# Reassignment of PSUM banks for the value products and the output and probability transposes in a pipelined attention kernel, with matching moves in the PE, ScalarE and VectorE step order

A Trainium2 kernel in raw Bass, reviewed for correctness before it was run.

## The reference

~~~python
import numpy as np
import jax
import jax.numpy as jnp
def _softmax(x, axis=-1):
    return jax.nn.softmax(x, axis=axis)
def _gelu(x):
    return jax.nn.gelu(x, approximate=True)
def _silu(x):
    return jax.nn.silu(x)
def _sigmoid(x):
    return jax.nn.sigmoid(x)
def _layernorm(x, axis=-1, eps=1e-05):
    m = jnp.mean(x, axis=axis, keepdims=True)
    v = jnp.var(x, axis=axis, keepdims=True)
    return (x - m) / jnp.sqrt(v + eps)
def _scatter_add(tgt, idx, src, axis=0):
    return tgt.at[idx].add(src)
def _segment_sum(src, seg, n):
    return jax.ops.segment_sum(src, seg, n)
kernel_name = 'mk_seq_postln_d1_jaxref_r8_a3535d'
def setup_inputs(seed: int=0):
    np.random.seed(seed)
    _w = jnp.asarray
    def _L0_attn_setup():
        import jax, jax.numpy as jnp
        import numpy as np
        H = 16
        D = 128
        M = 16
        ROPE = 64
        THETA = 10000.0
        WIN = 64
        CAP = 50.0
        G = 4
        HID = 256
        QC = 64
        INTER = 256
        def rope_cache(t):
            inv = 1.0 / THETA ** (jnp.arange(0, ROPE, 2, dtype=jnp.float32) / ROPE)
            ang = jnp.arange(t, dtype=jnp.float32)[:, None] * inv[None, :]
            return (jnp.cos(ang), jnp.sin(ang))
        def apply_partial_rope(x, cos, sin):
            x1 = x[..., :ROPE // 2]
            x2 = x[..., ROPE // 2:ROPE]
            rest = x[..., ROPE:]
            return jnp.concatenate([x1 * cos - x2 * sin, x1 * sin + x2 * cos, rest], axis=-1)
        def rmsnorm(x, w, eps=1e-06):
            return x * jax.lax.rsqrt(jnp.mean(x * x, axis=-1, keepdims=True) + eps) * w
        def attend(scores, mask, sink, v, sub):
            b, h, t, _ = scores.shape
            logits = jnp.where(mask, scores, jnp.float32(-1e+30))
            sink_col = jnp.broadcast_to(sink[None, :, None, None], (b, h, t, 1))
            probs = jax.nn.softmax(jnp.concatenate([logits, sink_col], axis=-1), axis=-1)[..., :-1]
            return jnp.einsum(sub, probs, v)
        key = jax.random.key(seed)
        ks = jax.random.split(key, 12)
        s = 0.02
        return {'h': jax.random.normal(ks[0], (2, 256, HID), dtype=jnp.float32), 'Wq_c': jax.random.normal(ks[1], (HID, QC), dtype=jnp.float32) * s, 'Wq_up': jax.random.normal(ks[2], (QC, H * D), dtype=jnp.float32) * s, 'Wk': jax.random.normal(ks[3], (HID, D), dtype=jnp.float32) * s, 'Wv': jax.random.normal(ks[4], (HID, D), dtype=jnp.float32) * s, 'W_comp': jax.random.normal(ks[5], (M * HID, D), dtype=jnp.float32) * s, 'q_norm_w': jnp.ones((D,), dtype=jnp.float32), 'k_norm_w': jnp.ones((D,), dtype=jnp.float32), 'sink': jnp.zeros((H,), dtype=jnp.float32), 'Wg': jax.random.normal(ks[6], (G, H // G * D, INTER), dtype=jnp.float32) * s, 'Wo': jax.random.normal(ks[7], (G * INTER, HID), dtype=jnp.float32) * s}
    _L0_attn_in = _L0_attn_setup()
    def _L0_ffn_setup():
        import jax, jax.numpy as jnp
        import numpy as np
        B, S, D_IN, D_OUT = (4, 256, 256, 256)
        EPS = 1e-10
        key = jax.random.key(seed)
        kx, kw, kb = jax.random.split(key, 3)
        x = jax.random.normal(kx, (B, S, D_IN), dtype=jnp.float32)
        weight = jax.random.normal(kw, (D_OUT, D_IN), dtype=jnp.float32) * 0.02
        bias = jax.random.normal(kb, (D_OUT,), dtype=jnp.float32) * 0.02
        return {'x': x, 'weight': weight, 'bias': bias}
    _L0_ffn_in = _L0_ffn_setup()
    _d = {'L0_attn_h': _L0_attn_in['h'], 'L0_attn_Wq_c': _L0_attn_in['Wq_c'], 'L0_attn_Wq_up': _L0_attn_in['Wq_up'], 'L0_attn_Wk': _L0_attn_in['Wk'], 'L0_attn_Wv': _L0_attn_in['Wv'], 'L0_attn_W_comp': _L0_attn_in['W_comp'], 'L0_attn_q_norm_w': _L0_attn_in['q_norm_w'], 'L0_attn_k_norm_w': _L0_attn_in['k_norm_w'], 'L0_attn_sink': _L0_attn_in['sink'], 'L0_attn_Wg': _L0_attn_in['Wg'], 'L0_attn_Wo': _L0_attn_in['Wo'], 'L0_ffn_weight': _L0_ffn_in['weight'], 'L0_ffn_bias': _L0_ffn_in['bias']}
    _x0 = _d['L0_attn_h']
    _d['L0_attn_h'] = jax.random.normal(jax.random.fold_in(jax.random.key(seed), 1), (2, 1024, 256), dtype=_x0.dtype)
    del _x0
    return _d
def reference(L0_attn_h, L0_attn_Wq_c, L0_attn_Wq_up, L0_attn_Wk, L0_attn_Wv, L0_attn_W_comp, L0_attn_q_norm_w, L0_attn_k_norm_w, L0_attn_sink, L0_attn_Wg, L0_attn_Wo, L0_ffn_weight, L0_ffn_bias):
    def _L0_attn_ref(h, Wq_c, Wq_up, Wk, Wv, W_comp, q_norm_w, k_norm_w, sink, Wg, Wo):
        import jax, jax.numpy as jnp
        import numpy as np
        H = 16
        D = 128
        M = 16
        ROPE = 64
        THETA = 10000.0
        WIN = 64
        CAP = 50.0
        G = 4
        HID = 256
        QC = 64
        INTER = 256
        def rope_cache(t):
            inv = 1.0 / THETA ** (jnp.arange(0, ROPE, 2, dtype=jnp.float32) / ROPE)
            ang = jnp.arange(t, dtype=jnp.float32)[:, None] * inv[None, :]
            return (jnp.cos(ang), jnp.sin(ang))
        def apply_partial_rope(x, cos, sin):
            x1 = x[..., :ROPE // 2]
            x2 = x[..., ROPE // 2:ROPE]
            rest = x[..., ROPE:]
            return jnp.concatenate([x1 * cos - x2 * sin, x1 * sin + x2 * cos, rest], axis=-1)
        def rmsnorm(x, w, eps=1e-06):
            return x * jax.lax.rsqrt(jnp.mean(x * x, axis=-1, keepdims=True) + eps) * w
        def attend(scores, mask, sink, v, sub):
            b, h, t, _ = scores.shape
            logits = jnp.where(mask, scores, jnp.float32(-1e+30))
            sink_col = jnp.broadcast_to(sink[None, :, None, None], (b, h, t, 1))
            probs = jax.nn.softmax(jnp.concatenate([logits, sink_col], axis=-1), axis=-1)[..., :-1]
            return jnp.einsum(sub, probs, v)
        b, t, _ = h.shape
        cos, sin = rope_cache(t)
        q = (h @ Wq_c @ Wq_up).reshape(b, t, H, D).transpose(0, 2, 1, 3)
        q = rmsnorm(apply_partial_rope(q, cos, sin), q_norm_w)
        k_sw = rmsnorm(apply_partial_rope(h @ Wk, cos, sin), k_norm_w)
        v_sw = h @ Wv
        nb = t // M
        ck = rmsnorm(h.reshape(b, nb, M * HID) @ W_comp, k_norm_w)
        scale = 1.0 / jnp.sqrt(jnp.float32(D))
        pos = jnp.arange(t)
        blk_end = jnp.arange(nb) * M + (M - 1)
        valid = blk_end[None, :] < pos[:, None]
        c_scores = jnp.einsum('bhtd,bnd->bhtn', q, ck) * scale
        c_out = attend(c_scores, valid[None, None], sink, ck, 'bhtn,bnd->bhtd')
        sw_scores = jnp.einsum('bhtd,bsd->bhts', q, k_sw) * scale
        sw_scores = CAP * jnp.tanh(sw_scores / CAP)
        sw_mask = (pos[None, :] <= pos[:, None]) & (pos[:, None] - pos[None, :] < WIN)
        sw_out = attend(sw_scores, sw_mask[None, None], sink, v_sw, 'bhts,bsd->bhtd')
        ao = (c_out + sw_out).transpose(0, 2, 1, 3).reshape(b, t, G, H // G * D)
        inter = jnp.einsum('btgf,gfi->btgi', ao, Wg)
        return inter.reshape(b, t, G * INTER) @ Wo
    def _L0_ffn_ref(x, weight, bias):
        import jax, jax.numpy as jnp
        import numpy as np
        B, S, D_IN, D_OUT = (4, 256, 256, 256)
        EPS = 1e-10
        scale = jnp.mean(jnp.abs(weight))
        w_t = jnp.clip(jnp.round(weight / (scale + EPS)), -1.0, 1.0)
        w_ste = weight + jax.lax.stop_gradient(w_t * scale - weight)
        return jnp.einsum('bsi,oi->bso', x, w_ste) + bias
    x = L0_attn_h
    x = _layernorm(x + _L0_attn_ref(x, L0_attn_Wq_c, L0_attn_Wq_up, L0_attn_Wk, L0_attn_Wv, L0_attn_W_comp, L0_attn_q_norm_w, L0_attn_k_norm_w, L0_attn_sink, L0_attn_Wg, L0_attn_Wo), axis=-1)
    x = _layernorm(x + _L0_ffn_ref(x, L0_ffn_weight, L0_ffn_bias), axis=-1)
    return x
_drawn_inputs = setup_inputs
def setup_inputs(seed=0):
    import zlib
    import numpy as np
    out = dict(_drawn_inputs(seed))
    spreads = {'L0_attn_q_norm_w': (1.0, 0.6), 'L0_attn_k_norm_w': (1.0, 0.6), 'L0_attn_sink': (0.0, 2.0)}
    factors = {'L0_attn_Wk': 3.495, 'L0_attn_Wv': 2.779, 'L0_ffn_bias': 2.848}
    for name, (base, spread) in spreads.items():
        noise = np.random.default_rng([zlib.crc32(name.encode()), seed]).standard_normal(out[name].shape)
        drawn = base * np.exp(spread * noise) if base else spread * noise
        out[name] = jnp.asarray(drawn.astype(out[name].dtype))
    for name, factor in factors.items():
        out[name] = (out[name] * factor).astype(out[name].dtype)
    return out
~~~

## The kernel before

This version passed the check below.

Parts that the change does not touch are left out, as marked.

~~~python
from contextlib import ExitStack
import concourse.bass as bass
import numpy as np
from concourse import mybir
BATCH, SEQ, HID = 2, 1024, 256
HEADS, D, QC = 16, 128, 64
BLK, WIN = 16, 64
ROPE = 64
GROUPS, INTER = 4, 256
CAP = 50.0
P = 128
NT = BATCH * SEQ // P
TPB = SEQ // P
NBLK = SEQ // BLK
PAIRS = HEADS // 2
KC = HID // P
VW = D + 1
VS = D + 2
SPAN = WIN + SEQ
SCALE = float(D) ** -0.5
TAB = 2 * ROPE
MASKED = -1e30
# ... lines 23 to 37 left out
def build(nc, h, wqc, wqup, wk, wv, wcomp, qnw, knw, sink, wg, wo, fw, fb, rope_t, block_t, window_t, out):
    f32, bf16, i32 = mybir.dt.float32, mybir.dt.bfloat16, mybir.dt.int32
    f32r, f16 = mybir.dt.float32r, mybir.dt.float16
    ALU, ACT, AX = mybir.AluOpType, mybir.ActivationFunctionType, mybir.AxisListType
# ... lines 42 to 45 left out
    with ctx:
        def sb(name, shape, dt=f32):
            return ctx.enter_context(nc.sbuf_tensor(name, shape, dt))
        def sem(name):
            return ctx.enter_context(nc.semaphore(name))
        H = sb("H", [P, NT, HID])
# ... lines 52 to 59 left out
        V = sb("V", [P, 2 * NT, VS])
# ... lines 61 to 63 left out
        CW = sb("CW", [P, BATCH, PAIRS, HID])
# ... lines 65 to 79 left out
        K = room_K[:, :].rearrange("p (t d) -> p t d", d=D)
# ... lines 81 to 92 left out
        E = part(room_comp, 0, "p (c a q) -> p c a q", c=2, q=WIN)
# ... lines 94 to 110 left out
        PS = ctx.enter_context(nc.psum_tensor("PS", [P, 8 * 512], f32))
        def bank(b, n=1):
            return PS[:, 512 * b:512 * (b + n)]
        s_h = [sem(f"s_h{g}") for g in range(4)]
# ... lines 115 to 132 left out
        def qbank(hf):
            return bank(2 - 2 * hf, 2)
        def wait(eng, s, value):
            if not isinstance(value, int) or value > 0:
                eng.wait_ge(s, value)
        NAMES = ("H", 8), ("K", 4), ("CR", 1), ("CK", 1), ("XC", 4), ("V", 4), ("FS", 1), ("KT", 4), ("CKT", 1), \
            ("WG", 8), ("FT", 1), ("WE", 8), ("CW", 8)
        starts = dict(zip((n for n, _ in NAMES), np.cumsum([0] + [c for _, c in NAMES]).tolist()))
        G_H, G_K, G_CR, G_CK, G_XC, G_V, G_FS, G_KT, G_CKT, G_WG, G_FT, G_WE, G_CW = starts.values()
# ... lines 142 to 170 left out
        def copied(eng, g):
# ... lines 172 to 177 left out
            before = [x for x in range(g + 1) if not (G_XC <= x < G_XC + 4 or G_KT <= x < G_KT + 5)]
            eng.wait_ge(s_eva if by_scalar[g] else s_evd, sum(by_scalar[x] == by_scalar[g] for x in before))
        PARTS = ((0, 0), (1, 0), (0, 1))
        def all_steps(body, eng):
# ... lines 182 to 191 left out
        def _(sp):
# ... lines 193 to 198 left out
            sp.dma_start(window_s[:, :, :], window_t).then_inc(s_tab, 16)
            sp.wait_ge(d_out, 1)
            sp.dma_start(out_v[0:P, :], res[:, :]).then_inc(s_out, 16)
            with sp.Fori(1, NT) as i:
                row = sp.snap(i * P)
                sp.wait_ge(d_out, i + 1)
                sp.dma_start(out_v[ds(row, P), :], res[:, :]).then_inc(s_out, 16)
            sp.wait_ge(s_out, 16 * NT + 16)
        @block_ctx.tensor
        def _(pe):
# ... lines 209 to 262 left out
            b = begin(G_FS)
            end(nc.tensor.matmul(b[:, 0:1], ones[:, :], fsum[:, :], start=True, stop=True))
            pe.wait_ge(s_kn, 1)
            for g in range(4):
                b = begin(G_KT + g)
                for t in range(4):
                    last = nc.tensor.transpose(b[:, t * P:(t + 1) * P], K[:, 4 * g + t, :], ident[:, :])
                end(last)
            b = begin(G_CKT)
            end(nc.tensor.transpose(b[:, 0:P], K[:, NT, :], ident[:, :]))
            pe.wait_ge(s_wg, 16)
            for g in range(8):
                b = begin(G_WG + g)
                for k in range(KC):
                    for f in range(2):
                        last = nc.tensor.transpose(b[:, (2 * k + f) * P:(2 * k + f + 1) * P],
                                                   wg_s[:, 2 * g + f, k * P:(k + 1) * P], ident[:, :])
                end(last)
            pe.wait_ge(s_fw, 1)
            b = begin(G_FT)
            for k in range(KC):
                for o in range(KC):
                    last = nc.tensor.transpose(b[:, (2 * k + o) * P:(2 * k + o + 1) * P],
                                               fw_s[:, o, k * P:(k + 1) * P], ident[:, :])
            end(last)
            for g in range(G_WE - 8, G_WE - 1):
                copied(pe, g)
            def output_weights():
                pe.wait_ge(s_wo, 16)
                copied(pe, G_FT)
                for g in range(8):
# ... lines 294 to 297 left out
                    for f in range(2):
                        hd = 2 * g + f
                        for k in range(KC):
                            last = nc.tensor.matmul(b[:, f * HID:(f + 1) * HID], wgT[:, k, hd * P:(hd + 1) * P],
                                                    wo_s[:, (hd // GROUPS) * KC + k, :], start=k == 0, stop=k == KC - 1)
                    end(last)
            def value_weights():
                pe.wait_ge(s_setd, 1)
                for g in range(8):
                    copied(pe, G_WE + g)
                    copied(pe, G_CW + g - 4)
                    b = begin(G_CW + g)
                    for f in range(2):
                        last = nc.tensor.matmul(b[:, f * HID:(f + 1) * HID], ckTv[:, :, :].rearrange("p b n -> p (b n)"),
                                                Weff[:, 2 * g + f, :], start=True, stop=True)
                    end(last)
            def step(i, front, mid, proj, ffn, last_norm):
                if front:
                    pe.wait_ge(a_xc, i + 2)
                    if isinstance(i, int):
                        wait(pe, d_ql, 2 * i + 2)
                    for hf in range(2):
                        wait(pe, *((a_at, 2 * i) if hf else (a_ct, 2 * i - 1)))
                        for n in (2 * hf, 2 * hf + 1):
                            for w in range(2):
                                last = nc.tensor.matmul(qbank(hf)[:, (n % 2) * 512:(n % 2 + 1) * 512], xcF[:, :], wqup_p[:, w, n * 512:(n + 1) * 512],
                                                        start=w == 0, stop=w == 1)
                        last.then_inc(p_q, 1)
                if isinstance(i, int) and i == 0:
                    copied(pe, G_CW + 6)
                    copied(pe, G_CW + 7)
                    pe.wait_ge(s_sets, 1)
                    pe.wait_ge(s_setd, 2)
                if mid:
                    pe.wait_ge(a_kw, i + 1)
                    pe.wait_ge(d_ql, 2 * i + 2)
                    for u, b in enumerate((4, 5, 6, 4)):
                        wait(pe, *((a_at, 2 * i - 1), (a_at, 2 * i - 1), (a_ct, 2 * i), (a_tanh, 4 * i + 1))[u])
                        c, hf = divmod(u, 2)
                        for n, (kp, qp) in enumerate(PARTS):
                            last = nc.tensor.matmul(bank(b), kTw[:, kp, c * WIN:c * WIN + P],
                                                    qT[:, qp, 8 * hf:8 * hf + 8, c * WIN:(c + 1) * WIN],
                                                    start=n == 0, stop=n == 2)
                        last.then_inc(p_sw, 1)
                    blocks = (i // TPB) * NBLK
                    maskrow = block_b[:, ds(i % TPB, 1), :].to_broadcast([P, 8, NBLK])
                    for hf in range(2):
                        pe.wait_ge(a_tanh, 4 * i + 2 + hf)
                        nc.tensor.matmul(bank(5 + hf), identb[:, :], maskrow, start=True, stop=True)
                        for hd in range(8):
                            for kp, qp in PARTS:
                                last = nc.tensor.matmul(bank(5 + hf)[:, hd * NBLK:(hd + 1) * NBLK],
                                                        qT[:, qp, 8 * hf + hd, :], ckTs[:, kp, ds(blocks, NBLK)],
                                                        start=False, stop=True, skip_group_check=True)
                    last.then_inc(p_cs, 1)
                if isinstance(i, int) and i == -1:
                    output_weights()
                o = bank(7)[:, 0:HID]
                if proj:
                    t = i - 1
                    pe.wait_ge(a_at, 2 * t + 2)
                    wait(pe, d_y, t)
                    wait(pe, d_fr, t - 1)
                    for hd in range(HEADS):
                        nc.tensor.matmul(o, aoT[:, hd // 2, hd % 2, :, :].rearrange("p c q -> p (c q)"), Weff[:, hd, :],
                                         start=hd == 0, stop=False)
                def values(c):
                    pe.wait_ge(g_mask, 2 * i + c + 1)
                    if c == 0:
                        pe.wait_ge(a_tanh, 4 * i + 4)
                        pe.wait_ge(a_ec, i + 1)
                    elif front:
                        pe.wait_ge(d_ql, 2 * i + 4)
                    for pr in range(PAIRS):
                        pv = bank((4, 0)[c] + pr // 3)[:, (pr % 3) * VW:(pr % 3 + 1) * VW]
                        last = nc.tensor.matmul(pv, Pm[:, c, 2 * pr:2 * pr + 2, :], V[:, ds(2 * i + c, 1), 0:VW],
                                                start=True, stop=True)
                    last.then_inc(p_pv, 1)
                if mid:
                    values(0)
                if front:
                    for hf in range(2):
                        pe.wait_ge(d_add, 2 * i + 3 + hf)
                        pe.wait_ge(d_qs, 2 * i + 3 + hf)
                        for hd in range(8):
                            last = nc.tensor.transpose(qbank(hf)[:, hd * P:(hd + 1) * P],
                                                       qs[:, 8 * hf + hd, :], ident[:, :])
                        last.then_inc(p_qt, 1)
                if isinstance(i, int) and i == -1:
                    value_weights()
                if proj:
                    pe.wait_ge(a_ct, 2 * t + 2)
                    bt = t // TPB
                    for pr in range(PAIRS):
                        last = nc.tensor.matmul(o, PcT[:, pr, :], CW[:, ds(bt, 1), pr, :],
                                                start=False, stop=pr == PAIRS - 1)
                    last.then_inc(p_o, 1)
                if mid:
                    values(1)
                if ffn:
                    pe.wait_ge(d_x1, i - 1)
                    wait(pe, d_fr, i - 2)
                    wait(pe, d_y, i if proj else NT)
                    for k in range(KC):
                        last = nc.tensor.transpose(bank(7)[:, HID + k * P:HID + (k + 1) * P],
                                                   x1[:, k * P:(k + 1) * P], ident[:, :])
                    last.then_inc(p_xt, 1)
                if mid:
                    pe.wait_ge(g_cn, i + 1)
                    for pr in range(4):
                        last = nc.tensor.transpose(bank(3)[:, pr * P:(pr + 1) * P], Pn[:, 2 * pr:2 * pr + 2, :],
                                                   ident[:, :])
                    last.then_inc(p_ct, 1)
                    pe.wait_ge(d_ao, 2 * i + 1)
                    for pr in range(PAIRS):
                        last = nc.tensor.transpose(bank(4, 2)[:, pr * P:(pr + 1) * P], ao[:, 0, pr, :], ident[:, :])
                    last.then_inc(p_at, 1)
                if ffn:
                    pe.wait_ge(a_xt, i - 1)
                    for k in range(KC):
                        last = nc.tensor.matmul(bank(7)[:, HID:2 * HID], x1T[:, k, :], wfT[:, k, :],
                                                start=k == 0, stop=k == KC - 1)
                    last.then_inc(p_f, 1)
                if mid:
                    pe.wait_ge(d_ao, 2 * i + 2)
                    for pr in range(PAIRS):
                        last = nc.tensor.transpose(bank(0, 2)[:, pr * P:(pr + 1) * P], ao[:, 1, pr, :], ident[:, :])
                    last.then_inc(p_at, 1)
                    for pr in range(4, 8):
                        last = nc.tensor.transpose(bank(6)[:, (pr - 4) * P:(pr - 3) * P],
                                                   Pn[:, 2 * pr:2 * pr + 2, :], ident[:, :])
                    last.then_inc(p_ct, 1)
            all_steps(step, pe)
        @block_ctx.scalar
        def _(act):
            act.dma_start(wk_s[:, :, :], wk.rearrange("(k p) n -> p k n", p=P)).then_inc(s_wk, 16)
            act.dma_start(wqc_s[:, :, :], wqc.rearrange("(k p) n -> p k n", p=P)).then_inc(s_wqc, 16)
            for r in range(2):
                act.dma_start(wqup_s[r * QC:(r + 1) * QC, :], wqup).then_inc(s_wq, 16)
            act.dma_start(fw_s[:, :, :], fw.rearrange("(k p) n -> p k n", p=P)).then_inc(s_small, 16)
            act.dma_start(wv_s[:, :, :], wv.rearrange("(k p) n -> p k n", p=P)).then_inc(s_wv, 16)
            act.dma_start(qw[:, :], qnw.rearrange("(p a) -> p a", a=1)).then_inc(s_small, 16)
            act.dma_start(kw[:, :], knw.rearrange("(p a) -> p a", a=1)).then_inc(s_small, 16)
            act.dma_start(sinkb[:, :], sink.partition_broadcast(P)).then_inc(s_small, 16)
            act.dma_start(fb_s[:, :], fb.partition_broadcast(P)).then_inc(s_small, 16)
            act.dma_start(block_f[:, :, :], block_t).then_inc(s_blk, 16)
            def evac(g, dst, src, scale=1.0):
# ... lines 445 to 483 left out
            def output_weights():
                for g in range(8):
                    evac(G_WE + g, Weff[:, 2 * g:2 * g + 2, :], two(G_WE + g))
            def narrow(dst, src, s):
                nc.scalar.activation(dst, src, ACT.Copy).then_inc(s, 1)
            def step(i, front, mid, proj, ffn, last_norm):
                if front:
                    if isinstance(i, int) and i == -1:
                        narrow(xcF[:, :], xcT[:, 0:P].bitcast(f32), a_xc)
                        act.wait_ge(s_lo, 9)
                        narrow(kTw[:, :, :], kT[:, :, 0:P + WIN], a_kw)
                    for hf in range(2):
                        act.wait_ge(p_q, 2 * i + 3 + hf)
                        wait(act, d_red, 2 * i + 2)
                        nc.scalar.activation(sq[:, 8 * hf:8 * hf + 8, :],
                                             qbank(hf).rearrange("p (a d) -> p a d", d=D),
                                             ACT.Square).then_inc(a_sq, 1)
                if isinstance(i, int) and i == -1:
                    output_weights()
                if mid:
                    for u, b in enumerate((4, 5, 6, 4)):
                        c, hf = divmod(u, 2)
                        if hf == 0:
                            wait(act, g_mask, 2 * i + c - 1)
                        act.wait_ge(p_sw, 4 * i + u + 1)
                        nc.scalar.activation(E[:, c, 8 * hf:8 * hf + 8, :], bank(b).rearrange("p (a q) -> p a q", q=WIN),
                                             ACT.Tanh, scale=SCALE / CAP).then_inc(a_tanh, 1)
                    for c in range(2):
                        act.wait_ge(a_tanh, 4 * i + 2 * c + 2)
                        nc.scalar.activation(E[:, c, :, :], E[:, c, :, :], ACT.Exp, scale=CAP).then_inc(a_es, 1)
                if front:
                    act.wait_ge(p_q, 2 * i + 4)
                    narrow(xcF[:, :], xcT[:, ds((i + 2) * P, P)].bitcast(f32), a_xc)
                    if mid:
                        act.wait_ge(p_sw, 4 * i + 4)
                        at = (i + 1) * P + ((i + 1) // TPB) * WIN
                        narrow(kTw[:, :, :], kT[:, :, ds(at, P + WIN)], a_kw)
                if mid:
                    act.wait_ge(d_cmax, i + 1)
                    wait(act, g_cn, i)
                    for hd in range(HEADS):
                        last = nc.scalar.activation(Ec[:, hd, :], bank(5, 2)[:, hd * NBLK:(hd + 1) * NBLK], ACT.Exp,
                                                    scale=SCALE, bias=mn[:, hd:hd + 1], accum_out=sc[:, hd:hd + 1])
                    last.then_inc(a_ec, 1)
                    act.wait_ge(d_cm, i + 1)
                    nc.scalar.activation(es[:, :], cm[:, :], ACT.Exp).then_inc(a_ecs, 1)
                if front:
                    for hf in range(2):
                        act.wait_ge(p_qt, 2 * i + 3 + hf)
                        narrow(qT[:, 0, 8 * hf:8 * hf + 8, :], qbank(hf).rearrange("p (a q) -> p a q", q=P), a_qt)
                if isinstance(i, int) and i == -1:
                    value_weights(act, nc.scalar.copy, s_eva, 0)
                if ffn:
                    act.wait_ge(p_xt, i - 1)
                    narrow(x1T[:, :, :], bank(7)[:, HID:2 * HID].rearrange("p (k n) -> p k n", k=KC), a_xt)
                if mid:
                    act.wait_ge(p_ct, 2 * i + 1)
                    narrow(PcT[:, 0:4, :], bank(3).rearrange("p (a q) -> p a q", q=P), a_ct)
                    act.wait_ge(p_at, 2 * i + 1)
                    narrow(aoT[:, :, :, 0, :], bank(4, 2).rearrange("p (a r q) -> p a r q", r=2, q=WIN), a_at)
                    act.wait_ge(p_at, 2 * i + 2)
                    narrow(aoT[:, :, :, 1, :], bank(0, 2).rearrange("p (a r q) -> p a r q", r=2, q=WIN), a_at)
                    act.wait_ge(p_ct, 2 * i + 2)
                    narrow(PcT[:, 4:8, :], bank(6).rearrange("p (a q) -> p a q", q=P), a_ct)
            all_steps(step, act)
        @block_ctx.vector
        def _(dve):
            V_ = nc.vector
            base, since = [0], [0]
            def link(ins):
                ins.then_inc(s_chain, 1)
                since[0] += 1
                dve.wait_ge(s_chain, base[0] + since[0])
            def after_link():
                dve.wait_ge(s_chain, base[0] + since[0])
            def chained(ins):
                ins.then_inc(s_chain, 1)
                since[0] += 1
            def rsqrt_part(n, x, yv, uv):
                after_link()
                if n == 0:
                    chained(V_.tensor_single_scalar(uv.bitcast(i32), x.bitcast(i32), 1, ALU.logical_shift_right))
                elif n == 1:
                    chained(V_.tensor_scalar(yv.bitcast(i32), uv.bitcast(i32), -1.0, float(0x5F3759DF), ALU.mult, ALU.add))
                elif n % 3 == 2:
                    chained(V_.tensor_tensor(uv, x, yv, ALU.mult))
                elif n % 3 == 0:
                    chained(V_.scalar_tensor_tensor(uv, uv, -0.5, yv, ALU.mult, ALU.mult))
                else:
                    chained(V_.scalar_tensor_tensor(yv, uv, 1.5, yv, ALU.add, ALU.mult))
            def rsqrt(x, yv, uv):
                for n in range(11):
                    rsqrt_part(n, x, yv, uv)
                after_link()
            def evac(g, dst, src, scale=None):
                dve.wait_ge(s_ps, g + 1)
                if scale is None:
                    V_.tensor_copy(dst, src).then_inc(s_evd, 1)
                else:
                    V_.tensor_scalar(dst, src, scale, None, ALU.mult).then_inc(s_evd, 1)
            V_.memset(ones[:, :], 1.0).then_inc(s_id, 1)
# ... lines 585 to 592 left out
            dve.wait_ge(s_sq, 1)
            link(V_.tensor_reduce(ssk[:, 0:NT], sqk, AX.X, ALU.add))
            if not by_scalar[G_CR]:
                evac(G_CR, ckr[:, :], gbank(G_CR)[:, 0:P])
            dve.wait_ge(s_hi, 1)
            V_.tensor_tensor(wqup_p[:, 1, :], wqup_s[:, :], wqup_p[:, 0, :].bitcast(f32), ALU.subtract).then_inc(s_lo, 1)
            if not by_scalar[G_CK]:
                evac(G_CK, K[:, NT, :], gbank(G_CK)[:, 0:D])
            copied(dve, G_CK)
            link(V_.tensor_tensor(sqk[:, 0, :], K[:, NT, :], K[:, NT, :], ALU.mult))
            link(V_.tensor_reduce(ssk[:, NT:], sqk[:, 0:1, :], AX.X, ALU.add))
            link(V_.tensor_scalar(nx[:, 0:NT + 1], ssk[:, :], 1.0 / D, 1e-6, ALU.mult, ALU.add))
            rsqrt(nx[:, 0:NT + 1], ny[:, 0:NT + 1], nu[:, 0:NT + 1])
# ... lines 606 to 613 left out
            for g in range(4):
                dve.wait_ge(s_hi, g + 2)
                V_.tensor_tensor(xcT[QC:P, g * 512:(g + 1) * 512], gbank(G_XC + g)[0:QC, :],
                                 xcT[0:QC, g * 512:(g + 1) * 512].bitcast(f32), ALU.subtract).then_inc(s_lo, 1)
            dve.wait_ge(s_kr, 1)
            V_.tensor_tensor(K[:, 0:NT, 0:ROPE], rt1[:, :, :], rt2[:, :, :], ALU.add).then_inc(s_kn, 1)
            dve.wait_ge(s_small, 80)
            V_.tensor_reduce(fsum[:, :], fw_s[:, :, :], AX.XY, ALU.add, apply_absolute_value=True).then_inc(s_fs, 1)
            link(V_.tensor_tensor(wqk[:, :], qw[:, :], kw[:, :], ALU.mult))
            for par in range(2):
# ... lines 624 to 626 left out
                link(V_.tensor_copy(dn[rows, :], sk))
            link(V_.tensor_tensor(skp[:, :], dn[:, :], skm[:, :], ALU.subtract))
            V_.tensor_copy(skp[:, 0:1], skp[:, 0:1]).then_inc(s_sm, 1)
            link(V_.tensor_scalar(sinkr[:, :], sinkb[:, :], 1.0 / SCALE, None, ALU.mult))
# ... lines 631 to 634 left out
            copied(dve, G_FS)
            link(V_.tensor_scalar(fthr[:, :], fscale[:, :], 1e-10, 0.5, ALU.add, ALU.mult))
            link(V_.tensor_scalar(fthn[:, :], fthr[:, :], -1.0, None, ALU.mult))
            V_.tensor_scalar(fw_a[:, :, :], fw_s[:, :, :], fthr[:, 0:1], fscale[:, 0:1], ALU.is_gt, ALU.mult)
            link(V_.tensor_scalar(fw_b[:, :, :], fw_s[:, :, :], fthn[:, 0:1], fscale[:, 0:1], ALU.is_lt, ALU.mult))
            V_.tensor_tensor(fw_s[:, :, :], fw_a[:, :, :], fw_b[:, :, :], ALU.subtract).then_inc(s_fw, 1)
            for g in range(4):
                dve.wait_ge(s_hi, 6 + g)
                hi, src, lo = key_parts(g)
                V_.scalar_tensor_tensor(lo, src, wqk[:, 0:1], hi, ALU.mult, ALU.subtract).then_inc(s_lo, 1)
            dve.wait_ge(s_ps, G_CKT + 1)
            hi, src, lo = key_parts(4)
            V_.tensor_scalar(ckTv[:, :, :].rearrange("p b n -> p (b n)"), src, kw[:, 0:1], None, ALU.mult).then_inc(s_setd, 1)
            dve.wait_ge(s_hi, 10)
            V_.scalar_tensor_tensor(lo, src, wqk[:, 0:1], hi, ALU.mult, ALU.subtract).then_inc(s_lo, 1)
            for g in ours(1, G_WG, 8):
                evac(G_WG + g, wgT[:, :, 2 * g * P:2 * g * P + 256], two(G_WG + g))
            if not by_scalar[G_FT]:
                evac(G_FT, wfT[:, :, :], two(G_FT))
            dve.wait_ge(s_e, 2)
            V_.memset(ny[:, :], 1.0).then_inc(s_out, 16)
            V_.memset(nu[:, :], 1.0).then_inc(s_setd, 1)
            link(V_.memset(nx[:, :], 1.0))
            base[0], since[0] = base[0] + since[0], 0
            NORM1, NORM2 = HEADS, HEADS + 1
            def step(i, front, mid, proj, ffn, last_norm):
                q = (nx[:, 0:HEADS + 2], ny[:, 0:HEADS + 2], nu[:, 0:HEADS + 2])
                S = bank(5, 2).rearrange("p (a n) -> p a n", n=NBLK)
                norms = front or ffn or last_norm
                if front:
                    t = i + 1
                    for hf in range(2):
                        dve.wait_ge(a_sq, 2 * t + hf + 1)
                        V_.tensor_reduce(ssq[:, 8 * hf:8 * hf + 8], sq[:, 8 * hf:8 * hf + 8, :], AX.X, ALU.add).then_inc(d_red, 1)
                    dve.wait_ge(d_red, 2 * t + 2)
                    chained(V_.tensor_scalar(nx[:, 0:HEADS], ssq[:, :], 1.0 / D, 1e-6, ALU.mult, ALU.add))
                if norms:
                    for n in range(4):
                        rsqrt_part(n, *q)
                if mid:
                    dve.wait_ge(p_cs, i + 1)
                    chained(V_.tensor_reduce(mc[:, :], S, AX.X, ALU.max))
                    after_link()
                    chained(V_.tensor_tensor(mm[:, :], mc[:, :], sinkr[:, :], ALU.max))
                    after_link()
                    wait(dve, a_ec, i)
                    V_.tensor_scalar(mn[:, :], mm[:, :], -SCALE, None, ALU.mult).then_inc(d_cmax, 1)
                    dve.wait_ge(d_cmax, i + 1)
                    wait(dve, a_ecs, i)
                    V_.tensor_tensor(cm[:, :], sinkb[:, :], mn[:, :], ALU.add).then_inc(d_cm, 1)
                if norms:
                    for n in range(4, 11):
                        rsqrt_part(n, *q)
                    after_link()
                if front:
                    wait(dve, p_qt, 2 * t)
                    for hf in range(2):
                        heads = slice(8 * hf, 8 * hf + 8)
                        V_.tensor_tensor(qs[:, heads, :], qbank(hf).rearrange("p (a d) -> p a d", d=D),
                                         ny[:, heads].unsqueeze(2).to_broadcast([P, 8, D]), ALU.mult).then_inc(d_qs, 1)
                    dve.wait_ge(d_qs, 2 * t + 2)
                    wait(dve, d_add, 2 * t)
                    tab = rope_s[:, ds(t % TPB, 1), :]
                    V_.tensor_tensor(rt1[:, :, :], qs[:, :, 0:ROPE], tab[:, :, 0:64].to_broadcast([P, HEADS, 64]),
                                     ALU.mult).then_inc(d_rope, 1)
                if ffn:
                    wait(dve, p_xt, i - 2)
                    V_.tensor_scalar(x1[:, :], y[:, :], mv[:, 0, 0:1], ny[:, NORM1:NORM1 + 1], ALU.subtract,
                                     ALU.mult).then_inc(d_x1, 1)
                if last_norm:
                    t3 = i - 3
                    dve.wait_ge(s_out, 16 * t3 + 16)
                    V_.tensor_scalar(res[:, :], z[:, :], mv[:, 1, 0:1], ny[:, NORM2:NORM2 + 1], ALU.subtract,
                                     ALU.mult).then_inc(d_out, 1)
                if front:
                    dve.wait_ge(d_rope, t + 1)
                    for hf in range(2):
                        heads = slice(8 * hf, 8 * hf + 8)
                        dve.wait_ge(g_rt, 2 * t + hf + 1)
                        V_.tensor_tensor(qs[:, heads, 0:ROPE], rt1[:, heads, :], rt2[:, heads, :], ALU.add).then_inc(d_add, 1)
                if mid:
                    dve.wait_ge(a_ec, i + 1)
                    dve.wait_ge(a_ecs, i + 1)
                    chained(V_.tensor_tensor(dc[:, :], sc[:, :], es[:, :], ALU.add))
                    after_link()
                    wait(dve, g_cn, i)
                    V_.reciprocal(rc[:, :], dc[:, :]).then_inc(d_rc, 1)
                def divide(c):
                    dve.wait_ge(p_pv, 2 * i + c + 1)
                    parts = []
                    for kb, n in enumerate((3, 3, 2)):
                        parts.append((slice(3 * kb, 3 * kb + n), n,
                                      bank((4, 0)[c] + kb)[:, 0:n * VW].rearrange("p (a d) -> p a d", d=VW)))
                    for pairs, n, pv in parts:
                        last = V_.tensor_tensor(dn[:, pairs], pv[:, :, D], e0[:, pairs], ALU.mult)
                    link(last)
                    link(V_.tensor_tensor(dn2[:, :], dn[:, :], e1[:, :], ALU.add))
                    link(V_.reciprocal(dn3[:, :], dn2[:, :]))
                    link(V_.tensor_tensor(r8[:, :], dn3[:, :], e0[:, :], ALU.mult))
                    wait(dve, p_at, 2 * i + c - 1)
                    for pairs, n, pv in parts:
                        last = V_.tensor_tensor(ao[:, c, pairs, :], pv[:, :, 0:D],
                                                r8[:, pairs].unsqueeze(2).to_broadcast([P, n, D]), ALU.mult)
                    last.then_inc(d_ao, 1)
                    dve.wait_ge(d_ao, 2 * i + c + 1)
                if mid:
                    divide(0)
                if front:
                    for hf in range(2):
                        heads = slice(8 * hf, 8 * hf + 8)
                        dve.wait_ge(a_qt, 2 * i + 3 + hf)
                        V_.tensor_tensor(qT[:, 1, heads, :], qbank(hf).rearrange("p (a q) -> p a q", q=P),
                                         qT[:, 0, heads, :], ALU.subtract).then_inc(d_ql, 1)
                if isinstance(i, int) and i == -1:
                    value_weights(dve, V_.tensor_copy, s_evd, 1)
                if proj:
                    dve.wait_ge(p_o, i)
                    if ffn:
                        dve.wait_ge(d_x1, i - 1)
                    V_.tensor_tensor(y[:, :], bank(7)[:, 0:HID], H[:, ds(i - 1, 1), :].rearrange("p a n -> p (a n)"),
                                     ALU.add).then_inc(d_y, 1)
                if mid:
                    divide(1)
                if ffn:
                    dve.wait_ge(p_f, i - 1)
                    dve.wait_ge(d_x1, i - 1)
                    if last_norm:
                        dve.wait_ge(d_out, i - 2)
                    V_.tensor_tensor(z[:, :], bank(7)[:, HID:2 * HID], x1[:, :], ALU.add).then_inc(d_fr, 1)
                if ffn:
                    dve.wait_ge(d_fr, i - 1)
                    chained(V_.tensor_tensor(z[:, :], z[:, :], fb_s[:, :], ALU.add))
                if proj:
                    dve.wait_ge(d_y, i)
                    chained(V_.bn_stats(bns[:, 0, :], y[:, :]))
                if ffn:
                    after_link()
                    chained(V_.bn_stats(bns[:, 1, :], z[:, :]))
                if proj or ffn:
                    after_link()
                    V_.memset(nu[:, 0:1], 0.0)
                    sets = slice(0 if proj else 1, 2 if ffn else 1)
                    for n in range(sets.start, sets.stop):
                        chained(V_.bn_aggr(mv[:, n, :], bns[:, n, :]))
                    after_link()
                    chained(V_.tensor_scalar(nx[:, HEADS + sets.start:HEADS + sets.stop], mv[:, sets, 1], 1e-5, None, ALU.add))
                    after_link()
            LINKS = 1 + 11 + 2 + 1 + 4 + 3 + 2 + 1 + 4
            def counted(i, *stages):
# ... lines 784 to 794 left out
        def _(pool):
            G = nc.gpsimd
            G.memset(ident[:, :], 0.0).then_inc(s_setp, 1)
            for bt in range(BATCH):
                last = G.memset(kT[:, :, bt * SPAN:bt * SPAN + WIN], 0.0)
# ... lines 800 to 803 left out
            pool.wait_ge(s_id, 2)
            G.tensor_copy(identb[:, :], ident[:, :]).then_inc(s_setp, 1)
            pool.wait_ge(s_tab, 32)
            pool.wait_ge(s_ks, 1)
# ... lines 808 to 811 left out
            last.then_inc(s_kr, 1)
            def step(i, front, mid, proj, ffn, last_norm):
                def mask(c):
                    pool.wait_ge(a_es, 2 * i + c + 1)
                    if c == 0 and front:
                        pool.wait_ge(d_red, 2 * i + 4)
                    wait(pool, p_pv, 2 * i + c - 1)
                    keep = window_s[:, 1:2, :] if c else window_s[:, ds(i % TPB, 1), :]
                    G.tensor_tensor(Pm[:, c, :, :], E[:, c, :, :], keep.to_broadcast([P, HEADS, WIN]),
# ... lines 821 to 835 left out
                if mid:
                    mask(1)
                    pool.wait_ge(d_rc, i + 1)
                    wait(pool, p_ct, 2 * i)
                    G.tensor_tensor(Pn[:, :, :], Ec[:, :, :], rc[:, :].unsqueeze(2).to_broadcast([P, HEADS, NBLK]),
                                    ALU.mult).then_inc(g_cn, 1)
            all_steps(step, pool)
_INS = ["L0_attn_h", "L0_attn_Wq_c", "L0_attn_Wq_up", "L0_attn_Wk", "L0_attn_Wv", "L0_attn_W_comp",
        "L0_attn_q_norm_w", "L0_attn_k_norm_w", "L0_attn_sink", "L0_attn_Wg", "L0_attn_Wo",
        "L0_ffn_weight", "L0_ffn_bias"]
def kernel(**inputs):
# ... lines 847 to 854 left out
    args = [nc.dram_tensor(n, a.shape, _mybir.dt.from_np(a.dtype), kind="ExternalInput").ap()
            for n, a in arrays.items()]
    out = nc.dram_tensor("out", (BATCH, SEQ, HID), _mybir.dt.float32, kind="ExternalOutput").ap()
# ... lines 858 to 860 left out
~~~

## The change

The change gives both window halves' value products banks 4 to 6, so the second half no longer has to wait for the next tile's transposed queries to leave banks 0 to 2. The transposes at the end of a step move to the freed banks: output half 0 to banks 2 and 3, the compressed probabilities to banks 0 and 1, and output half 1 to banks 4 and 5. On the vector engine more of the Newton iteration runs before the compressed scores arrive. The first division is pulled ahead of the reciprocal, `x1` and `res`, so the second value product can start sooner.

~~~diff
--- before.py
+++ after.py
@@ -316,9 +316,9 @@
                     pe.wait_ge(a_xc, i + 2)
                     if isinstance(i, int):
                         wait(pe, d_ql, 2 * i + 2)
                     for hf in range(2):
-                        wait(pe, *((a_at, 2 * i) if hf else (a_ct, 2 * i - 1)))
+                        wait(pe, *((a_ct, 2 * i) if hf else (a_at, 2 * i - 1)))
                         for n in (2 * hf, 2 * hf + 1):
                             for w in range(2):
                                 last = nc.tensor.matmul(qbank(hf)[:, (n % 2) * 512:(n % 2 + 1) * 512], xcF[:, :], wqup_p[:, w, n * 512:(n + 1) * 512],
                                                         start=w == 0, stop=w == 1)
@@ -331,9 +331,9 @@
                 if mid:
                     pe.wait_ge(a_kw, i + 1)
                     pe.wait_ge(d_ql, 2 * i + 2)
                     for u, b in enumerate((4, 5, 6, 4)):
-                        wait(pe, *((a_at, 2 * i - 1), (a_at, 2 * i - 1), (a_ct, 2 * i), (a_tanh, 4 * i + 1))[u])
+                        wait(pe, *((a_at, 2 * i), (a_at, 2 * i), (d_ao, 2 * i), (a_tanh, 4 * i + 1))[u])
                         c, hf = divmod(u, 2)
                         for n, (kp, qp) in enumerate(PARTS):
                             last = nc.tensor.matmul(bank(b), kTw[:, kp, c * WIN:c * WIN + P],
                                                     qT[:, qp, 8 * hf:8 * hf + 8, c * WIN:(c + 1) * WIN],
@@ -365,12 +365,12 @@
                     pe.wait_ge(g_mask, 2 * i + c + 1)
                     if c == 0:
                         pe.wait_ge(a_tanh, 4 * i + 4)
                         pe.wait_ge(a_ec, i + 1)
-                    elif front:
-                        pe.wait_ge(d_ql, 2 * i + 4)
+                    else:
+                        pe.wait_ge(d_ao, 2 * i + 1)
                     for pr in range(PAIRS):
-                        pv = bank((4, 0)[c] + pr // 3)[:, (pr % 3) * VW:(pr % 3 + 1) * VW]
+                        pv = bank(4 + pr // 3)[:, (pr % 3) * VW:(pr % 3 + 1) * VW]
                         last = nc.tensor.matmul(pv, Pm[:, c, 2 * pr:2 * pr + 2, :], V[:, ds(2 * i + c, 1), 0:VW],
                                                 start=True, stop=True)
                     last.then_inc(p_pv, 1)
                 if mid:
@@ -401,33 +401,33 @@
                     for k in range(KC):
                         last = nc.tensor.transpose(bank(7)[:, HID + k * P:HID + (k + 1) * P],
                                                    x1[:, k * P:(k + 1) * P], ident[:, :])
                     last.then_inc(p_xt, 1)
-                if mid:
+                def probs_T(n):
+                    for pr in range(4 * n, 4 * n + 4):
+                        last = nc.tensor.transpose(bank(n)[:, (pr % 4) * P:(pr % 4 + 1) * P],
+                                                   Pn[:, 2 * pr:2 * pr + 2, :], ident[:, :])
+                    last.then_inc(p_ct, 1)
+                def output_T(c):
+                    pe.wait_ge(d_ao, 2 * i + c + 1)
+                    for pr in range(PAIRS):
+                        last = nc.tensor.transpose(bank((2, 4)[c], 2)[:, pr * P:(pr + 1) * P], ao[:, c, pr, :], ident[:, :])
+                    last.then_inc(p_at, 1)
+                if mid:
+                    if front:
+                        pe.wait_ge(d_ql, 2 * i + 4)
+                    output_T(0)
                     pe.wait_ge(g_cn, i + 1)
-                    for pr in range(4):
-                        last = nc.tensor.transpose(bank(3)[:, pr * P:(pr + 1) * P], Pn[:, 2 * pr:2 * pr + 2, :],
-                                                   ident[:, :])
-                    last.then_inc(p_ct, 1)
-                    pe.wait_ge(d_ao, 2 * i + 1)
-                    for pr in range(PAIRS):
-                        last = nc.tensor.transpose(bank(4, 2)[:, pr * P:(pr + 1) * P], ao[:, 0, pr, :], ident[:, :])
-                    last.then_inc(p_at, 1)
+                    probs_T(0)
                 if ffn:
                     pe.wait_ge(a_xt, i - 1)
                     for k in range(KC):
                         last = nc.tensor.matmul(bank(7)[:, HID:2 * HID], x1T[:, k, :], wfT[:, k, :],
                                                 start=k == 0, stop=k == KC - 1)
                     last.then_inc(p_f, 1)
                 if mid:
-                    pe.wait_ge(d_ao, 2 * i + 2)
-                    for pr in range(PAIRS):
-                        last = nc.tensor.transpose(bank(0, 2)[:, pr * P:(pr + 1) * P], ao[:, 1, pr, :], ident[:, :])
-                    last.then_inc(p_at, 1)
-                    for pr in range(4, 8):
-                        last = nc.tensor.transpose(bank(6)[:, (pr - 4) * P:(pr - 3) * P],
-                                                   Pn[:, 2 * pr:2 * pr + 2, :], ident[:, :])
-                    last.then_inc(p_ct, 1)
+                    probs_T(1)
+                    output_T(1)
             all_steps(step, pe)
         @block_ctx.scalar
         def _(act):
             act.dma_start(wk_s[:, :, :], wk.rearrange("(k p) n -> p k n", p=P)).then_inc(s_wk, 16)
@@ -536,16 +536,16 @@
                 if ffn:
                     act.wait_ge(p_xt, i - 1)
                     narrow(x1T[:, :, :], bank(7)[:, HID:2 * HID].rearrange("p (k n) -> p k n", k=KC), a_xt)
                 if mid:
-                    act.wait_ge(p_ct, 2 * i + 1)
-                    narrow(PcT[:, 0:4, :], bank(3).rearrange("p (a q) -> p a q", q=P), a_ct)
-                    act.wait_ge(p_at, 2 * i + 1)
-                    narrow(aoT[:, :, :, 0, :], bank(4, 2).rearrange("p (a r q) -> p a r q", r=2, q=WIN), a_at)
-                    act.wait_ge(p_at, 2 * i + 2)
-                    narrow(aoT[:, :, :, 1, :], bank(0, 2).rearrange("p (a r q) -> p a r q", r=2, q=WIN), a_at)
-                    act.wait_ge(p_ct, 2 * i + 2)
-                    narrow(PcT[:, 4:8, :], bank(6).rearrange("p (a q) -> p a q", q=P), a_ct)
+                    def output_T(c):
+                        act.wait_ge(p_at, 2 * i + c + 1)
+                        narrow(aoT[:, :, :, c, :], bank((2, 4)[c], 2).rearrange("p (a r q) -> p a r q", r=2, q=WIN), a_at)
+                    output_T(0)
+                    for n in range(2):
+                        act.wait_ge(p_ct, 2 * i + n + 1)
+                        narrow(PcT[:, 4 * n:4 * n + 4, :], bank(n).rearrange("p (a q) -> p a q", q=P), a_ct)
+                    output_T(1)
             all_steps(step, act)
         @block_ctx.vector
         def _(dve):
             V_ = nc.vector
@@ -668,9 +668,9 @@
                         V_.tensor_reduce(ssq[:, 8 * hf:8 * hf + 8], sq[:, 8 * hf:8 * hf + 8, :], AX.X, ALU.add).then_inc(d_red, 1)
                     dve.wait_ge(d_red, 2 * t + 2)
                     chained(V_.tensor_scalar(nx[:, 0:HEADS], ssq[:, :], 1.0 / D, 1e-6, ALU.mult, ALU.add))
                 if norms:
-                    for n in range(4):
+                    for n in range(8):
                         rsqrt_part(n, *q)
                 if mid:
                     dve.wait_ge(p_cs, i + 1)
                     chained(V_.tensor_reduce(mc[:, :], S, AX.X, ALU.max))
@@ -682,9 +682,9 @@
                     dve.wait_ge(d_cmax, i + 1)
                     wait(dve, a_ecs, i)
                     V_.tensor_tensor(cm[:, :], sinkb[:, :], mn[:, :], ALU.add).then_inc(d_cm, 1)
                 if norms:
-                    for n in range(4, 11):
+                    for n in range(8, 11):
                         rsqrt_part(n, *q)
                     after_link()
                 if front:
                     wait(dve, p_qt, 2 * t)
@@ -696,36 +696,20 @@
                     wait(dve, d_add, 2 * t)
                     tab = rope_s[:, ds(t % TPB, 1), :]
                     V_.tensor_tensor(rt1[:, :, :], qs[:, :, 0:ROPE], tab[:, :, 0:64].to_broadcast([P, HEADS, 64]),
                                      ALU.mult).then_inc(d_rope, 1)
-                if ffn:
-                    wait(dve, p_xt, i - 2)
-                    V_.tensor_scalar(x1[:, :], y[:, :], mv[:, 0, 0:1], ny[:, NORM1:NORM1 + 1], ALU.subtract,
-                                     ALU.mult).then_inc(d_x1, 1)
-                if last_norm:
-                    t3 = i - 3
-                    dve.wait_ge(s_out, 16 * t3 + 16)
-                    V_.tensor_scalar(res[:, :], z[:, :], mv[:, 1, 0:1], ny[:, NORM2:NORM2 + 1], ALU.subtract,
-                                     ALU.mult).then_inc(d_out, 1)
                 if front:
                     dve.wait_ge(d_rope, t + 1)
                     for hf in range(2):
                         heads = slice(8 * hf, 8 * hf + 8)
                         dve.wait_ge(g_rt, 2 * t + hf + 1)
                         V_.tensor_tensor(qs[:, heads, 0:ROPE], rt1[:, heads, :], rt2[:, heads, :], ALU.add).then_inc(d_add, 1)
-                if mid:
-                    dve.wait_ge(a_ec, i + 1)
-                    dve.wait_ge(a_ecs, i + 1)
-                    chained(V_.tensor_tensor(dc[:, :], sc[:, :], es[:, :], ALU.add))
-                    after_link()
-                    wait(dve, g_cn, i)
-                    V_.reciprocal(rc[:, :], dc[:, :]).then_inc(d_rc, 1)
                 def divide(c):
                     dve.wait_ge(p_pv, 2 * i + c + 1)
                     parts = []
                     for kb, n in enumerate((3, 3, 2)):
                         parts.append((slice(3 * kb, 3 * kb + n), n,
-                                      bank((4, 0)[c] + kb)[:, 0:n * VW].rearrange("p (a d) -> p a d", d=VW)))
+                                      bank(4 + kb)[:, 0:n * VW].rearrange("p (a d) -> p a d", d=VW)))
                     for pairs, n, pv in parts:
                         last = V_.tensor_tensor(dn[:, pairs], pv[:, :, D], e0[:, pairs], ALU.mult)
                     link(last)
                     link(V_.tensor_tensor(dn2[:, :], dn[:, :], e1[:, :], ALU.add))
@@ -738,8 +722,24 @@
                     last.then_inc(d_ao, 1)
                     dve.wait_ge(d_ao, 2 * i + c + 1)
                 if mid:
                     divide(0)
+                if mid:
+                    dve.wait_ge(a_ec, i + 1)
+                    dve.wait_ge(a_ecs, i + 1)
+                    chained(V_.tensor_tensor(dc[:, :], sc[:, :], es[:, :], ALU.add))
+                    after_link()
+                    wait(dve, g_cn, i)
+                    V_.reciprocal(rc[:, :], dc[:, :]).then_inc(d_rc, 1)
+                if ffn:
+                    wait(dve, p_xt, i - 2)
+                    V_.tensor_scalar(x1[:, :], y[:, :], mv[:, 0, 0:1], ny[:, NORM1:NORM1 + 1], ALU.subtract,
+                                     ALU.mult).then_inc(d_x1, 1)
+                if last_norm:
+                    t3 = i - 3
+                    dve.wait_ge(s_out, 16 * t3 + 16)
+                    V_.tensor_scalar(res[:, :], z[:, :], mv[:, 1, 0:1], ny[:, NORM2:NORM2 + 1], ALU.subtract,
+                                     ALU.mult).then_inc(d_out, 1)
                 if front:
                     for hf in range(2):
                         heads = slice(8 * hf, 8 * hf + 8)
                         dve.wait_ge(a_qt, 2 * i + 3 + hf)
~~~

## The check

The check is the build for the chip, then a run in the instruction-level simulator with its race detector on. The run must end, and the outputs must be finite and agree with the reference within bounds. The ways it can end:

A. it passes
B. a data race: two accesses to the same memory (SBUF, PSUM or DRAM) that nothing orders, a PSUM bank conflict among them
C. a semaphore race: a wait that different increments can meet, or an increment or clear that is not ordered with a wait and can change what the wait sees
D. deadlock or hang: instructions wait on each other for ever, whether the build finds the cycle, the simulator stops, or the run times out
E. NaN or inf turns up in an output or on the way
F. wrong values: finite, but they differ from the reference by more than the check allows
G. a read of memory that was never written or still holds another tile's data, or an access out of bounds
H. the build refuses the kernel: no space, an operand or instruction that the hardware rules do not allow, or a check of the builder such as low-precision accumulation
I. the chip stops the program with an error

## The review, before the run

The greatest risk is a PSUM bank rewritten before its last reader has finished, so each bank is traced through step i. Per step, `a_at`, `a_ct`, `d_ao`, `p_at`, `p_ct` and `p_pv` each rise by 2. Half c is number 2i+c+1.

**Banks 2 and 3.**
- q (hf 0), the query transposes and `output_T(0)` use them in that order.
- `output_T(0)` follows `pe.wait_ge(d_ql, 2 * i + 4)`, so both ScalarE's and VectorE's reads of the transposed queries are over.
- The next q (hf 0) waits `a_at >= 2i-1`, which is exactly the previous `output_T(0)` narrow.
- At i=0 there is no earlier mid, and the integer-only `wait(pe, d_ql, 2 * i + 2)` covers it.
- At the last mid step (i=15, no front) the `d_ql` wait is skipped. The window scores have already waited `a_at >= 30`, which includes count 29.

**Banks 0 and 1.**
- q (hf 1), the query transposes and `probs_T(0)`/`probs_T(1)` use them.
- The next q (hf 1) waits `a_ct >= 2i`, so both narrows are done.
- At i=15 the CW matmuls wait `a_ct >= 2t+2 = 30` before `probs_T`.

**Banks 4, 5 and 6.**
- Window scores u0 and u1 wait `a_at >= 2i`, the previous `output_T(1)` narrow.
- u2 on bank 6 waits `d_ao >= 2i`, the previous `divide(1)`.
- u3 waits for tanh of u0.
- The compressed scores wait `a_tanh` 4i+2 and 4i+3.
- `values(0)` waits `a_tanh` 4i+4 and `a_ec` i+1. The latter follows `d_cmax`, so VectorE's max has also been read.
- `values(1)` waits `d_ao >= 2i+1`, after every `divide(0)` read.
- `output_T(1)` waits `d_ao >= 2i+2`, after `divide(1)`.

**Bank 7.** The order o, `d_y`, x1 transposes, `a_xt`, FFN, `d_fr` is unchanged. From step 0 on, nothing else enters the bank.

**SBUF reuse.**
- `ao[:, c]` is protected by `wait(dve, p_at, 2 * i + c - 1)`, and the c order of `p_at` is kept.
- `aoT` and `PcT` are overwritten only after `p_at`/`p_ct` of step i. These follow the projection's reads in PE order.
- The projection waits for full counts (`a_at` 2t+2, `a_ct` 2t+2), so swapping the narrows is harmless.
- `Pn`, `Ec`, `rc` and `Pm` keep their waits.

**VectorE on its own engine.** The kernel guards same-engine hazards, so the moved instructions matter.
- `x1` reads `y`, `mv` and `ny` after `after_link`, and `y` is rewritten only after `d_x1 >= i-1`.
- `res` reads `z`, and `z` is rewritten only after `d_out`.
- `dc` to `rc` is joined by `after_link`. Links in `divide(1)` and later stand before the next `dc`.
- The rsqrt split at 8 still runs parts 0 to 10 once, each behind `after_link`.
- Chain increments stay at 29 per full step, equal to `LINKS`.

**Deadlock.**
- `divide(0)` needs `values(0)`, which needs `g_mask`, `a_ec` and earlier-step counts. It needs neither `x1` nor `d_rc`.
- Query transposes need `d_add`, issued before `divide(0)`.
- `values(1)` needs `d_ao` 2i+1 and the second mask; the pool issues that mask before it waits for `d_rc`.
- The x1 transposes need `d_x1` and `d_y`. `d_y` needs `a_qt` and `p_o`, both already available by then.
- `output_T(0)` needs nothing later. `probs_T` needs `g_cn`, hence `d_rc`, which precedes `y`.
- ScalarE's order (x1T, output 0, probabilities 0 and 1, output 1) matches PE's order.

**Shapes.** Three value slices take 387 of 512 columns, and eight transposes take exactly two banks. The rearranges and dtypes are the old ones, and the arithmetic is unchanged.

The place that deserves the least trust is the `front`-only `d_ql` wait before `output_T(0)`, because the no-front step relies on indirect cover. The numbers above close it. The omitted pool lines and buffer-sharing lines are a residual risk.

Chances: A 0.92, B 0.03, C 0.01, D 0.02, E 0.003, F 0.007, G 0.005, H 0.004, I 0.001.

Forecast: A.

## The result

The version passed the check.

## Which parts matter

Each of these was run through the same check:

- the change without its part at lines 422 to 547 (from `pe.wait_ge(d_ao, 2 * i + 2)`) of the kernel before: failed with a data race ("PsumBankConflict: PSUM bank conflict (core 0): Activation READ(PS) and the earlier DVE READ(PS) both use PSUM bank 4, partitions 0-31, and nothing orders them: the earlier instruction is DVE instruction #148 and engine Activation is only synchronized with DVE instructions through #141. Two engines may not access one 2048-byte PSUM bank within the same 32-partition quadrant at the same time, reads included and whether or not their bytes overlap (here partitions 0-127 on DVE and 0-127 on Activation): the bank is one single-ported RAM per partition and the ")
- the change without its part at lines 700 to 721 (from `if ffn:`) of the kernel before: was refused by the build ("AssertionError: 30 /   line 549, in build: @block_ctx.vector /   line 809, in _: all_steps(counted, dve)")

## Why

The change rotates PSUM banks among PE, ScalarE and VectorE. It holds because PE's writes, the readers' bank numbers and the reuse waits all moved together.

**Value products, banks 4 to 6.** Both halves now use `bank(4 + pr // 3)`. `values(1)` therefore overwrites what `divide(0)` reads, and `pe.wait_ge(d_ao, 2 * i + 1)` orders the two: that count rises on the last product of `divide(0)`, after its reads of all three banks. The old `d_ql` wait stood only under `front`. In those steps VectorE raises `d_ql` after `divide(0)`, so it would still have ordered the two; in the last mid step it is absent, and `values(1)` could have written under VectorE's reads (not run).

**Output half 1, banks 4 and 5.** `output_T(1)` first waits `d_ao >= 2i+2`, which is the end of `divide(1)`. The next window scores wait `(a_at, 2 * i)`, the narrow of half 1 from the step before. The old count, `2 * i - 1`, covers only half 0 of that step, which now sits in banks 2 and 3. It would have left banks 4 and 5 open to a write under ScalarE's read (not run).

**Bank 6.** The third window score waits `(d_ao, 2 * i)`. PE has already waited for that same count in `output_T(1)` of the previous step, so program order covers it too.

**PE and ScalarE must name the same bank.** The first left-out run bears on this. It restored the old PE tail and all of ScalarE's old narrows, and kept `output_T(0)` in banks 2 and 3 and `values(1)` in banks 4 to 6. ScalarE then read banks 4 and 5 once `p_at` reached 2i+1. That count proves `divide(0)` is over but says nothing of `divide(1)`. The tool reports an unordered ScalarE read and VectorE read of bank 4, which fits `divide(1)`. In the full change that ScalarE read uses `bank((2, 4)[c], 2)`, so half 0 is read from banks 2 and 3.

**Banks 0 to 3.** `qbank(0)` is banks 2 and 3; `qbank(1)` is banks 0 and 1. With `front`, `pe.wait_ge(d_ql, 2 * i + 4)` closes the query reads of all four before `output_T(0)` and `probs_T`. The next query products wait `a_at >= 2i-1` for banks 2 and 3, and `a_ct >= 2i` for banks 0 and 1.

In the last mid step, i = 15, there is no `front`. There `pe.wait_ge(d_ql, 2 * i + 2)` asks for 32, the window scores ask `a_at >= 30`, and the projection asks `a_ct >= 30`. All the older readers are covered.

**VectorE order.** `divide(0)` now precedes the reciprocal, `x1` and `res`. It needs `p_pv`, hence `values(0)`, hence `a_ec`, hence `d_cmax`, which VectorE has already issued. `d_add`, which PE's query transposes need before `values(1)`, is also issued earlier. No cycle forms.

**Chain counts.** `LINKS` sums to 29. The second left-out run kept the old copies of `x1`, `res` and the reciprocal beside the new ones. The duplicated `chained(V_.tensor_tensor(dc[:, :], ...))` adds one link, and the build stopped with `AssertionError: 30`. The full change moves that link without adding one. Splitting the iteration at 8 still runs parts 0 to 10 once each.

**Not settled.** The run with 30 links stops at the build, so it tells nothing of ordering. The single wait slips above were not run, and nothing shown measures whether the step became faster.

## On a chip

The pass rests on the simulator and its race detector; the PSUM page of the Trainium skill says that a collision on a bank and quadrant makes the run complete with status 1004, with colliding reads mostly returning wrong data, so the bank waits matter there too. No chip run and no timing is shown, so the gain of the new order and behaviour under real engine timing stay open.

## The review in hindsight

The forecast was right. The deciding step was going bank by bank with counts: `a_at >= 2i` as the previous `output_T(1)` narrow, `d_ao >= 2i+1` before `values(1)`, and `a_at` 30 and `a_ct` 30 standing in where `front` is absent. It did not name the `d_ql` wait for 32 in that step. Its statement that chain increments "stay at 29 per full step, equal to `LINKS`" is borne out by the run that reached 30.

Two small gaps remain. For ScalarE it named the narrows as readers and said that their order matches PE's; it did not set each narrow's bank number beside the bank PE wrote, although the first left-out run shows that this pairing matters. It also listed the `d_ao >= 2i` wait as the guard of bank 6 without noticing that PE had already passed the same count in `output_T(1)` of the previous step.

## What to carry to other kernels

When PSUM banks are reassigned in a hand-synchronised pipeline, write for each bank the sequence of writer, reader and next writer, and check that reader and writer name the same bank under the same count. A reader left on its old bank can collide with another engine's read, since the Trainium skill's PSUM page counts read against read as a collision. When a result moves to another bank, work out again which bank each count now frees. When linked instructions move, recount the links per step against the declared total.
